# A change to a kernel

A Trainium2 kernel in Tile for eight cores. Each change is traced through the code before it is run; then its result is given, and at the end why.

## The inputs

From the reference program:

~~~python
kernel_name = 'mk_hybrid_d1_jaxref_r8_749510'
~~~

The reference program's inputs, by name, type and shape, before any split over the cores:

~~~text
L0_attn_a_h: bfloat16 [8, 512, 128]
L0_attn_a_Wl: bfloat16 [128, 128]
L0_attn_a_Wr: bfloat16 [128, 128]
L0_attn_a_att_l: bfloat16 [1, 16]
L0_attn_a_att_r: bfloat16 [1, 16]
L0_attn_a_Wf: bfloat16 [128, 128]
L0_attn_a_ln_gamma: bfloat16 [128]
L0_attn_a_ln_beta: bfloat16 [128]
L0_attn_b_Wq: bfloat16 [128, 128]
L0_attn_b_Wk: bfloat16 [128, 128]
L0_attn_b_Wv: bfloat16 [128, 128]
L0_attn_b_Wo: bfloat16 [128, 128]
L0_attn_b_bo: bfloat16 [128]
L0_ffn_router_w: bfloat16 [8, 128]
L0_ffn_w1: bfloat16 [8, 128, 512]
L0_ffn_w2: bfloat16 [8, 512, 128]
~~~

## The kernel

This version passes the check below.

~~~python
import numpy as np
import concourse.bass as bass
from concourse import mybir
F32 = mybir.dt.float32
BF16 = mybir.dt.bfloat16
U32 = mybir.dt.uint32
I32 = mybir.dt.int32
ACT = mybir.ActivationFunctionType
ALU = mybir.AluOpType
AX = mybir.AxisListType
P = 128
EPS = 1e-5
SHIFT, LO, TINY, BIG = 50.0, 1e-30, 1e-37, 1e30
BOUND = ((SHIFT + 81.0) / (128.0 * 8.0 ** -0.5)) ** 8
def input_shard_spec():
    return {"L0_attn_a_h": (("core_a", "core_b", "hbm"), None, None)}
def _consts():
    import ml_dtypes
    bf = ml_dtypes.bfloat16
    p = np.arange(P)
    ident = np.eye(P)
    upper = (p[:, None] < p[None, :]).astype(np.float32)
    incl = upper + ident
    ones = np.ones((P, P))
    block = (p[:, None] // 16 == p[None, :] // 16).astype(np.float32)
    rep16 = (p[:, None] == p[None, :] % 16).astype(np.float32)
    diag = (p[:, None] <= p[None, :]).astype(np.float32)
    off = (p[:, None] > p[None, :]).astype(np.float32)
    sel = (((p[:, None] // 8) % 4) == np.arange(4)[None, :]).astype(np.float32)
    thr = np.broadcast_to(1024.0 * np.arange(9)[None, :], (P, 9))
    iota = np.broadcast_to(np.arange(8.0)[None, :], (P, 8))
    a1 = np.concatenate([ident, block, ones, rep16], 1).astype(bf)
    head = (p[:, None] // 8 == p[None, :] // 8).astype(np.float32)
    a2 = np.concatenate([head, upper, incl, diag, off, -30000.0 * (1 - diag), -30000.0 * (1 - off)], 1).astype(bf)
    f = np.concatenate([sel, thr, iota, np.full((P, 1), EPS), np.ones((P, 1)), ident], 1).astype(np.float32)
    dim = 8
    inv = 1.0 / 10000.0 ** (np.arange(0, dim, 2, dtype=np.float32) / dim)
    fr = np.arange(512, dtype=np.float32)[:, None] * inv[None, :].astype(np.float32)
    emb = np.concatenate([fr, fr], -1)
    cos, sin = np.cos(emb).T, np.sin(emb).T
    sgn = np.where(np.arange(8) < 4, -1.0, 1.0)[:, None]
    cosT = np.tile(cos, (16, 1))
    sinT = np.tile(sin * sgn, (16, 1))
    sc = 8.0 ** -0.5
    cs = np.concatenate([cosT * sc, sinT * sc, cosT, sinT], 1).astype(bf)
    r, e = np.arange(64) // 8, np.arange(64) % 8
    base = np.stack([(e[:, None] < np.arange(8)) | ((e[:, None] == np.arange(8)) & (r[:, None] < k)) for k in range(8)])
    return a1, a2, f, cs, base.astype(np.float32)
def kernel(tc, ins, outs):
    nc = tc.nc
    out = outs[0]
    x_d = ins["L0_attn_a_h"]
    consts = _consts()
    a1_d, a2_d, f_d, cs_d, base_d = (nc.inline_tensor(v, name=f"c_{i}") for i, v in enumerate(consts))
    with (
        tc.sbuf_pool(name="cst", bufs=1) as cst,
        tc.sbuf_pool(name="wk", bufs=2) as wk,
        tc.sbuf_pool(name="hp", bufs=10) as hp,
        tc.psum_pool(name="pb", bufs=2) as pb,
        tc.psum_pool(name="py", bufs=2) as py,
        tc.psum_pool(name="ps", bufs=2) as ps,
    ):
        uid = [0]
        def nm(s):
            uid[0] += 1
            return f"{s}_{uid[0]}"
        def C(shape, dt, name):
            return cst.tile(shape, dt, name=nm(name))
        def B(shape, dt, name):
            return pb.tile(shape, dt, name=nm(name), tag="b")
        def Y(shape, dt, name):
            return py.tile(shape, dt, name=nm(name), tag="y")
        def S(shape, dt, name):
            return ps.tile(shape, dt, name=nm(name), tag="s")
        def load(eng, shape, src, name, dt=BF16):
            t = C(shape, dt, name)
            eng.dma_start(out=t[:], in_=src)
            return t
        nc.scalar.preload_act_table_set("natural_log_exp_and_others")
        x_sb = C([P, 4, P], BF16, "x_sb")
        nc.sync.dma_start(out=x_sb[:].rearrange("p (a b) d -> p a b d", b=2), in_=x_d[0].rearrange("(a p b) d -> p a b d", a=2, b=2))
        wr_raw = load(nc.scalar, [P, P], ins["L0_attn_a_Wr"][:, :], "wr_raw")
        ca = load(nc.sync, [P, 4 * P], a1_d[:, :], "ca")
        ident, block, ones, rep16 = (ca[:, i * P:(i + 1) * P] for i in range(4))
        att16 = load(nc.scalar, [16, 1], ins["L0_attn_a_att_r"][:, :].rearrange("o d -> d o"), "att16")
        wf_raw = load(nc.sync, [P, P], ins["L0_attn_a_Wf"][:, :], "wf_raw")
        cf = load(nc.sync, [P, consts[2].shape[1]], f_d[:, :], "cf", F32)
        sel4, thr, iota, one1 = cf[:, 0:4], cf[:, 4:13], cf[:, 13:21], cf[:, 22:23]
        identf = cf[:, 23:23 + P]
        epsc = C([P, 1], F32, "epsc")
        nc.vector.memset(epsc[:], EPS)
        rw_raw = load(nc.sync, [8, P], ins["L0_ffn_router_w"][:, :], "rw_raw")
        gam = load(nc.sync, [P, P], ins["L0_attn_a_ln_gamma"][:].unsqueeze(0).to_broadcast([P, P]), "gam")
        bet = load(nc.sync, [P, P], ins["L0_attn_a_ln_beta"][:].unsqueeze(0).to_broadcast([P, P]), "bet")
        wq_raw, wk_raw, wv_raw, wo_raw = (load(nc.sync, [P, P], ins["L0_attn_b_" + k][:, :], k) for k in ("Wq", "Wk", "Wv", "Wo"))
        ca2 = load(nc.sync, [P, 7 * P], a2_d[:, :], "ca2")
        w1 = C([P, 8, 512], BF16, "w1")
        w2 = C([P, 8, 4, P], BF16, "w2")
        for n, c in enumerate((0, 4)):
            nc.sync.dma_start(out=w1[:, c:c + 4], in_=ins["L0_ffn_w1"][c:c + 4].rearrange("e d f -> d e f"))
            nc.sync.dma_start(out=w2[:, c:c + 4], in_=ins["L0_ffn_w2"][c:c + 4].rearrange("e (p j) d -> p e j d", j=4))
        head, upper, incl = (ca2[:, i * P:(i + 1) * P] for i in range(3))
        masks, bars = ca2[:, 3 * P:5 * P], ca2[:, 5 * P:7 * P]
        cs = load(nc.sync, [P, 4, 512], cs_d[:, :].rearrange("p (a t) -> p a t", a=4), "cs")
        bo = load(nc.gpsimd, [P, P], ins["L0_attn_b_bo"][:].unsqueeze(0).to_broadcast([P, P]), "bo")
        pid = nc.gpsimd.partition_id()
        before = load(nc.gpsimd, [64, 8], base_d[bass.ds(pid, 1), :, :].rearrange("o p e -> (o p) e"), "before", F32)
        def H(t, a):
            return t[:, 2 * a:2 * a + 2]
        def stats(src, a0, n, mv, by_act=False):
            st = wk.tile([P, 4, 6], F32, name=nm("st"), tag="st")
            for t in range(n):
                nc.vector.bn_stats(st[:, t, :], src[:, a0 + t, :])
            for t in range(n):
                nc.vector.bn_aggr(mv[:, a0 + t, :], st[:, t, :])
            v = mv[:, a0:a0 + n, 1]
            if by_act:
                ln = wk.tile([P, n], F32, name=nm("ln"), tag="ln")
                nc.scalar.activation(ln[:], v, ACT.Ln, bias=epsc[:])
                return nc.scalar.activation(v, ln[:], ACT.Exp, scale=-0.5)
            w = wk.tile([P, n], F32, name=nm("nw_w"), tag="nw_w")
            a = wk.tile([P, n], F32, name=nm("nw_a"), tag="nw_a")
            r = wk.tile([P, n], F32, name=nm("nw_r"), tag="nw_r")
            nc.vector.tensor_scalar(w[:], v, EPS, -0.5, op0=ALU.add, op1=ALU.mult)
            nc.vector.tensor_scalar(r[:].bitcast(I32), w[:].bitcast(I32), -0.5, float(0x5F3759DF - 2**22 - 2**30), op0=ALU.mult, op1=ALU.add)
            for it in range(2):
                for t in range(n):
                    c = slice(t, t + 1)
                    nc.vector.scalar_tensor_tensor(a[:, c], r[:, c], r[:, c], w[:, c], op0=ALU.mult, op1=ALU.mult)
                for t in range(n):
                    c = slice(t, t + 1)
                    nc.vector.scalar_tensor_tensor(v[:, c] if it else r[:, c], a[:, c], 1.5, r[:, c], op0=ALU.add, op1=ALU.mult)
        def normalize(dst, src, mv, a0, n):
            for t in range(a0, a0 + n):
                last = nc.vector.tensor_scalar(dst[:, t, :], src[:, t, :], mv[:, t, 0:1], mv[:, t, 1:2], op0=ALU.subtract, op1=ALU.mult)
            return last
        def transposed(src, name):
            pt = S([P, P], BF16, "pt")
            nc.tensor.transpose(pt[:], src[:], ident)
            w = C([P, P], BF16, name)
            nc.scalar.copy(w[:], pt[:])
            return w
        mv0 = C([P, 4, 2], F32, "mv0")
        stats(x_sb, 0, 4, mv0, by_act=True)
        hn = C([P, 4, P], BF16, "hn")
        normalize(hn, x_sb, mv0, 0, 4)
        WrT = transposed(wr_raw, "WrT")
        attp = S([P, 1], F32, "attp")
        nc.tensor.matmul(attp[:], rep16[0:16, :], att16[:], start=True, stop=True)
        attf = C([P, 1], F32, "attf")
        nc.scalar.copy(attf[:], attp[:])
        Afull = C([P, P], BF16, "Afull")
        nc.scalar.activation(Afull[:], block, ACT.Copy, scale=attf[:, 0:1])
        gp = S([P, P], F32, "gp")
        nc.tensor.matmul(gp[:], wr_raw[:], Afull[:], start=True, stop=True)
        G01 = C([P, P], BF16, "G01")
        nc.scalar.activation(G01[:], gp[:], ACT.Copy, scale=0.01)
        WfT = transposed(wf_raw, "WfT")
        pt = Y([P, 512], BF16, "ptT")
        for t in range(4):
            nc.tensor.transpose(pt[:, t * P:(t + 1) * P], hn[:, t, :], ident)
        hnT = C([P, 512], BF16, "hnT")
        nc.vector.tensor_copy(hnT[:], pt[:])
        frT = Y([P, 512], F32, "frT")
        nc.tensor.matmul(frT[:], WrT[:], hnT[:], start=True, stop=True)
        lk = C([P, 512], BF16, "lk")
        nc.scalar.activation(lk[:], frT[:], ACT.Relu, scale=0.99)
        srT = S([P, 512], F32, "srT")
        nc.tensor.matmul(srT[:], G01[:], hnT[:], start=True, stop=False)
        nc.tensor.matmul(srT[:], Afull[:], lk[:], start=False, stop=True)
        nmax = C([P, 1], F32, "nmax")
        nc.vector.tensor_reduce(nmax[:], srT[:], axis=AX.X, op=ALU.max, negate=True)
        pa = C([P, 512], F32, "pa")
        la = C([P, 1], F32, "la")
        nc.scalar.activation(pa[:], srT[:], ACT.Exp, bias=nmax[:], accum_out=la[:])
        scr = C([P, 512], F32, "scr")
        ctx = C([P, 1], F32, "ctx")
        nc.vector.scalar_tensor_tensor(scr[:], pa[:], 1.0, frT[:], op0=ALU.mult, op1=ALU.mult, accum_out=ctx[:])
        rl = C([P, 1], F32, "rl")
        nc.vector.reciprocal(rl[:], la[:])
        c32 = C([P, 1], F32, "c32")
        chi, clo = C([P, 1], BF16, "chi"), C([P, 1], BF16, "clo")
        nc.vector.tensor_scalar(c32[:], ctx[:], rl[:, 0:1], None, op0=ALU.mult)
        nc.vector.tensor_scalar(chi[:], ctx[:], rl[:, 0:1], None, op0=ALU.mult)
        nc.vector.tensor_tensor(clo[:], c32[:], chi[:], op=ALU.subtract)
        okp = C([P, 1], F32, "okp")
        def rotated(w):
            r = C([P, P], BF16, "rot")
            wv, rv = (t[:].rearrange("p (h u i) -> p h u i", u=2, i=4) for t in (w, r))
            nc.gpsimd.tensor_copy(rv[:, :, 0, :], wv[:, :, 1, :])
            nc.gpsimd.tensor_copy(rv[:, :, 1, :], wv[:, :, 0, :])
            return r
        ws = {}
        g, G = C([P, 2, P], F32, "g"), C([P, 2, P], BF16, "G")
        f = C([P, 2], F32, "f")
        def b_weights():
            for k, raw in (("q", wq_raw), ("ku", wk_raw), ("v", wv_raw), ("o", wo_raw)):
                ws[k] = transposed(raw, "w" + k)
            ws["qr"] = rotated(ws["q"])
            gp = S([P, 2, P], F32, "gp")
            for n, k in enumerate(("q", "ku")):
                nc.tensor.matmul(gp[:, n, :], ws[k][:], ws[k][:], start=True, stop=True)
            nc.scalar.copy(g[:], gp[:])
            nc.gpsimd.tensor_scalar(G[:], g[:], 1e4, -1e4, op0=ALU.min, op1=ALU.max)
            nc.gpsimd.tensor_tensor(G[:], G[:], head.unsqueeze(1).to_broadcast([P, 2, P]), op=ALU.mult)
        def b_norms():
            g2p = S([P, 2, P], F32, "g2p")
            for n in range(2):
                nc.tensor.matmul(g2p[:, n, :], G[:, n, :], G[:, n, :], start=True, stop=True)
            for n in range(2):
                nc.scalar.activation(g[:, n, :], g2p[:, n, :], ACT.Square, accum_out=f[:, n:n + 1])
        def b_bound():
            fb = C([P, 2], BF16, "fb")
            nc.gpsimd.tensor_copy(fb[:], f[:])
            fh_ = S([P, 2], F32, "fhead")
            nc.tensor.matmul(fh_[:], head, fb[:], start=True, stop=True)
            nc.scalar.copy(f[:], fh_[:])
            nc.gpsimd.tensor_scalar(okp[:], f[:, 0:1], f[:, 1:2], BOUND, op0=ALU.mult, op1=ALU.is_le)
        def b_key_weights():
            wk_ok = C([P, P], BF16, "wk_ok")
            nc.gpsimd.tensor_scalar(wk_ok[:], wk_raw[:], okp[:, 0:1], None, op0=ALU.mult)
            ws["k"] = transposed(wk_ok, "wk")
            ws["kr"] = rotated(ws["k"])
        b_weights()
        fh = Y([P, P], F32, "fh")
        nc.tensor.matmul(fh[:], chi[:].to_broadcast([P, P]), WfT[:], start=True, stop=False)
        nc.tensor.matmul(fh[:], clo[:].to_broadcast([P, P]), WfT[:], start=False, stop=True)
        xb = C([P, 4, P], F32, "xb")
        nc.gpsimd.tensor_tensor(xb[:], x_sb[:], bet[:].unsqueeze(1).to_broadcast([P, 4, P]), op=ALU.add)
        y = C([P, 4, P], F32, "y")
        z = C([P, 4, P], F32, "z")
        x1 = C([P, 4, P], F32, "x1")
        mv1 = C([P, 4, 2], F32, "mv1")
        def attn_a_y(a):
            for t in (2 * a, 2 * a + 1):
                nc.vector.scalar_tensor_tensor(y[:, t, :], x_sb[:, t, :], mv0[:, t, 1:2], fh[:], op0=ALU.mult, op1=ALU.add)
        def attn_a_tail(a, by_act):
            stats(y, 2 * a, 2, mv1, by_act)
            for t in (2 * a, 2 * a + 1):
                nc.vector.scalar_tensor_tensor(z[:, t, :], y[:, t, :], mv1[:, t, 0:1], gam[:], op0=ALU.subtract, op1=ALU.mult)
            for t in (2 * a, 2 * a + 1):
                nc.vector.scalar_tensor_tensor(x1[:, t, :], z[:, t, :], mv1[:, t, 1:2], xb[:, t, :], op0=ALU.mult, op1=ALU.add)
        rsum = C([8, 1], F32, "rsum")
        rwc = C([8, P], F32, "rwc")
        rwT = C([P, 8], F32, "rwT")
        def router_weights():
            nc.vector.tensor_reduce(rsum[:], rw_raw[:], axis=AX.X, op=ALU.add)
            nc.vector.tensor_scalar(rsum[:], rsum[:], 1.0 / P, None, op0=ALU.mult)
            nc.vector.tensor_scalar(rwc[:], rw_raw[:], rsum[:, 0:1], None, op0=ALU.subtract)
            ptr = S([P, 8], F32, "ptr")
            nc.tensor.transpose(ptr[:], rwc[:], identf[0:8, 0:8])
            nc.vector.tensor_copy(rwT[:], ptr[:])
        def warm(n):
            w = B([P, 4, 256], F32, "warm")
            for i in range(n):
                nc.tensor.matmul(w[:, i % 4, :], ident, ca[:, 0:256], start=True, stop=True)
        class Moe:
            def __init__(self, x_in, dst):
                self.x_in, self.dst = x_in, dst
                self.mv = C([P, 4, 2], F32, "mv")
                self.xn = C([P, 4, P], BF16, "xn")
                self.xTf = C([P, 4, P], F32, "xTf")
                self.xnT = C([P, 4, P], BF16, "xnT")
                self.top = C([P, 4, 8], F32, "top")
                self.idx = C([P, 4, 8], U32, "idx")
                self.mk = C([P, 4, 2, 8], BF16, "mk")
                self.M = C([P, 4, 8], BF16, "M")
                self.ybf = C([P, 2, 8, 2, P], BF16, "ybf")
                self.D = C([P, 4, 8, P], BF16, "D")
                self.cw = C([P, 4, 8], F32, "cw")
                self.cwb = C([P, 4, 8], BF16, "cwb")
                self.sum = C([P, 4, P], F32, "sum")
            def prep(self, a, by_act=False, fill=False):
                pf = S([P, 2, P], F32, "pf")
                for b in range(2):
                    nc.tensor.transpose(pf[:, b, :], self.x_in[:, 2 * a + b, :], identf)
                self.rstd = stats(self.x_in, 2 * a, 2, self.mv, by_act)
                if fill:
                    warm(8)
                normalize(self.xn, self.x_in, self.mv, 2 * a, 2)
                pt = S([P, 2, P], BF16, "ptx")
                for b in range(2):
                    nc.tensor.transpose(pt[:, b, :], self.xn[:, 2 * a + b, :], ident)
                if fill:
                    warm(2)
                nc.vector.tensor_copy(H(self.xnT, a), pt[:])
                nc.vector.tensor_copy(H(self.xTf, a), pf[:])
            def route(self, a):
                lg = S([P, 2, 8], F32, "lg")
                for b in range(2):
                    nc.tensor.matmul(lg[:, b, :], self.xTf[:, 2 * a + b, :], rwT[:], start=True, stop=True)
                for b in range(2):
                    nc.vector.max(self.top[:, 2 * a + b, :], lg[:, b, :])
                for b in range(2):
                    nc.vector.max_index(self.idx[:, 2 * a + b, :], self.top[:, 2 * a + b, :], lg[:, b, :])
                mk = H(self.mk, a)
                nc.vector.tensor_tensor(mk, H(self.idx, a)[:, :, 0:2].unsqueeze(3).to_broadcast([P, 2, 2, 8]),
                                        iota.unsqueeze(1).unsqueeze(1).to_broadcast([P, 2, 2, 8]), op=ALU.is_equal)
                nc.vector.tensor_tensor(H(self.M, a), mk[:, :, 0, :], mk[:, :, 1, :], op=ALU.add)
            def counts(self, ok=None):
                n = P + (2 if ok is not None else 0)
                M = self.M
                cp = S([8, n], F32, "cp")
                for t in range(4):
                    nc.tensor.matmul(cp[:, 0:P], M[:, t, :], ones, start=t == 0, stop=t == 3, skip_group_check=True)
                if ok is not None:
                    nc.tensor.matmul(cp[:, P:n], ones[:, 0:8], ok, start=True, stop=True, skip_group_check=True)
                cnt = C([8, n], F32, "cnt")
                nc.vector.tensor_copy(cnt[:], cp[:])
                allc = C([64, n], F32, "allc")
                with tc.collective(replica_groups=[list(range(8))], shared_outs=[allc[:]], sems=1) as cc:
                    (recv,) = cc.sems
                    inc = cc.remote_dma_broadcast_einops(allc[:], cnt[:], remote_sem=recv, repeat="R p f -> S (R p) f")
                    cc.wait_inc(recv, inc, acquire=[allc[:]])
                rk = S([P, 2, 2, 8], F32, "rk")
                Mv = M[:].rearrange("p (a b) e -> p a b e", b=2)
                def mm(o, l, r, **kw):
                    nc.tensor.matmul(o, l, r, skip_group_check=True, **kw)
                mm(rk[:], upper, Mv[:, :, 1:2, :].to_broadcast([P, 2, 2, 8]), start=True, stop=False)
                mm(rk[:, :, 0, :], upper, Mv[:, :, 0, :], start=False, stop=False)
                mm(rk[:, :, 1, :], incl, Mv[:, :, 0, :], start=False, stop=False)
                for b in range(2):
                    mm(rk[:, 1, :, :], ones, Mv[:, 0, b:b + 1, :].to_broadcast([P, 2, 8]), start=False, stop=False)
                top, wt = self.top, C([P, 4, 2], F32, "wt")
                nc.vector.tensor_tensor(wt[:, :, 0], top[:, :, 0], top[:, :, 1], op=ALU.subtract)
                nc.vector.tensor_tensor(wt[:, :, 0], wt[:, :, 0], self.mv[:, :, 1], op=ALU.mult)
                nc.scalar.activation(wt[:, :, 0], wt[:, :, 0], ACT.Tanh, scale=0.5)
                nc.vector.tensor_scalar(wt[:, :, 1], wt[:, :, 0], -0.5, 0.5, op0=ALU.mult, op1=ALU.add)
                nc.vector.tensor_scalar(wt[:, :, 0], wt[:, :, 0], 0.5, 0.5, op0=ALU.mult, op1=ALU.add)
                mm(rk[:], allc[:, 0:P], before[:].unsqueeze(1).unsqueeze(1).to_broadcast([64, 2, 2, 8]), start=False, stop=True)
                rk4 = rk[:].rearrange("p a b e -> p (a b) e")
                mkr = C([P, 4, 2, 8], F32, "mkr")
                nc.vector.tensor_tensor(mkr[:], self.mk[:], rk4.unsqueeze(2).to_broadcast([P, 4, 2, 8]), op=ALU.mult)
                pos = C([P, 8], F32, "pos")
                nc.vector.tensor_reduce(pos[:], mkr[:].rearrange("p t k e -> p (t k) e"), axis=AX.X, op=ALU.add)
                ge = C([P, 8, 9], F32, "ge")
                nc.vector.tensor_tensor(ge[:], pos[:].unsqueeze(2).to_broadcast([P, 8, 9]), thr.unsqueeze(1).to_broadcast([P, 8, 9]), op=ALU.is_ge)
                oh = C([P, 8, 8], F32, "oh")
                nc.vector.tensor_tensor(oh[:], ge[:, :, 0:8], ge[:, :, 1:9], op=ALU.subtract)
                nc.vector.tensor_tensor(oh[:], oh[:], wt[:].rearrange("p t k -> p (t k)").unsqueeze(2).to_broadcast([P, 8, 8]), op=ALU.mult)
                ohv = oh[:].rearrange("p (t k) c -> p t k c", k=2)
                nc.vector.tensor_tensor(self.cw[:], ohv[:, :, 0, :], ohv[:, :, 1, :], op=ALU.add)
                nc.vector.tensor_copy(self.cwb[:], self.cw[:])
                return allc
            def up(self, a, c):
                hps = B([P, 4, 256], F32, "hps")
                for j in range(4):
                    nc.tensor.matmul(hps[:, j, :], w1[:, c, j::4], H(self.xnT, a).rearrange("p b q -> p (b q)"), start=True, stop=True)
                ht = hp.tile([P, 4, 2, P], BF16, name=nm("ht"), tag="ht")
                self.last = nc.scalar.activation(ht[:].rearrange("p j b q -> p (j b q)"), hps[:].rearrange("p j q -> p (j q)"), ACT.Gelu)
                return ht
            def down(self, a, c, ht, keep, pool):
                if c >= keep:
                    yp = Y([P, 2, P], F32, "yd")
                else:
                    if c % 2 == 0:
                        self.yp = Y([P, 2, 2, P], F32, "yp")
                    yp = self.yp[:, c % 2]
                for b in range(2):
                    for j in range(4):
                        nc.tensor.matmul(yp[:, b, :], ht[:, j, b, :], w2[:, c, j, :], start=j == 0, stop=j == 3)
                d, s = H(self.dst, a), H(self.sum, a)
                if c >= keep:
                    for b in range(2):
                        nc.vector.scalar_tensor_tensor(d[:, b, :] if c == 7 else s[:, b, :], yp[:, b, :], self.cw[:, 2 * a + b, c:c + 1],
                                                       s[:, b, :], op0=ALU.mult, op1=ALU.add)
                elif c % 2:
                    nc.scalar.copy(self.ybf[:, a, c - 1:c + 1], self.yp[:])
                if c == keep - 1:
                    self.gather(a, keep, d if keep == 8 else s, pool)
            def gather(self, a, n, d, pool):
                D = H(self.D, a)
                for b, lo, hi, eng in pool:
                    eng.tensor_tensor(D[:, b, lo:hi], ident.unsqueeze(1).to_broadcast([P, hi - lo, P]),
                                      self.cwb[:, 2 * a + b, lo:hi].unsqueeze(2).to_broadcast([P, hi - lo, P]), op=ALU.mult)
                acc = S([P, 2, P], F32, "acc")
                for b in range(2):
                    for c in range(n):
                        nc.tensor.matmul(acc[:, b, :], D[:, b, c, :], self.ybf[:, a, c, b, :], start=c == 0, stop=c == n - 1)
                nc.vector.tensor_tensor(d, acc[:], H(self.x_in, a), op=ALU.add)
            def work(self, a, keep, pool):
                return [(lambda c=c: self.up(a, c), lambda ht, c=c: self.down(a, c, ht, keep, pool)) for c in range(8)]
        x2 = C([P, 4, P], F32, "x2")
        xq = C([P, 4, P], BF16, "xq")
        xqT = C([P, 512], BF16, "xqT")
        qk = C([P, 2, 512], BF16, "qk")
        k4 = C([P, 4, 512], BF16, "k4")
        va = C([P, 4, 16, 9], BF16, "va")
        nc.gpsimd.memset(va[:], 1.0)
        shift = C([P, 1], F32, "shift")
        nc.gpsimd.memset(shift[:], -SHIFT)
        tiny = C([1, P], BF16, "tiny")
        nc.gpsimd.memset(tiny[:], TINY)
        sums = C([1, 32, 9], BF16, "sums")
        nc.gpsimd.memset(sums[:], 0.0)
        nc.gpsimd.memset(sums[:, :, 8], 1.0)
        x2b = C([P, 4, P], F32, "x2b")
        mv2 = C([P, 4, 2], F32, "mv2")
        okb = C([P, 2], F32, "okb")
        okh = C([P, 2], BF16, "okh")
        ready = [None]
        def b_qk(a, wk_, wkr_):
            sl = slice(256 * a, 256 * a + 256)
            pa_ = S([P, 2, 256], F32, "qk_a")
            nc.tensor.matmul(pa_[:, 0, :], ws["q"][:], xqT[:, sl], start=True, stop=True)
            nc.tensor.matmul(pa_[:, 1, :], wk_[:], xqT[:, sl], start=True, stop=True)
            t1 = wk.tile([P, 2, 256], BF16, name=nm("t1"), tag="t1")
            nc.vector.tensor_tensor(t1[:], pa_[:], cs[:, 0:4:2, sl], op=ALU.mult)
            pr_ = S([P, 2, 256], F32, "qk_r")
            nc.tensor.matmul(pr_[:, 0, :], ws["qr"][:], xqT[:, sl], start=True, stop=True)
            nc.tensor.matmul(pr_[:, 1, :], wkr_[:], xqT[:, sl], start=True, stop=True)
            t2 = wk.tile([P, 2, 256], BF16, name=nm("t2"), tag="t2")
            nc.vector.tensor_tensor(t2[:], pr_[:], cs[:, 1:4:2, sl], op=ALU.mult)
            nc.vector.tensor_tensor(qk[:, :, sl], t1[:], t2[:], op=ALU.add)
            for i in range(4):
                ready[0] = nc.vector.tensor_scalar(k4[:, i, sl], qk[:, 1, sl], sel4[:, i:i + 1], None, op0=ALU.mult)
        def b_prep(a, by_act=False):
            stats(x2, 2 * a, 2, mv2, by_act)
            normalize(xq, x2, mv2, 2 * a, 2)
            nc.gpsimd.tensor_tensor(H(x2b, a), H(x2, a), bo[:].unsqueeze(1).to_broadcast([P, 2, P]), op=ALU.add)
            pt = S([P, 2, P], BF16, "ptq")
            for b in range(2):
                nc.tensor.transpose(pt[:, b, :], xq[:, 2 * a + b, :], ident)
            sl = slice(256 * a, 256 * a + 256)
            nc.vector.tensor_copy(xqT[:, sl].rearrange("p (q b) -> p b q", b=2), pt[:])
            b_qk(a, ws["k"], ws["kr"])
            vp = S([P, 2, P], F32, "vp")
            for n in range(2):
                nc.tensor.matmul(vp[:, n, :], xqT[:, (2 * a + n) * P:(2 * a + n + 1) * P], ws["v"][:], start=True, stop=True)
            nc.vector.tensor_copy(va[:, 2 * a:2 * a + 2, :, 0:8], vp[:].rearrange("p n (h d) -> p n h d", d=8))
        def new_op():
            op = Y([P, 2, 16, 9], F32, "op")
            nc.tensor.matmul(op[:].rearrange("p n h d -> p (n h d)"), tiny[:], sums[:].rearrange("o h d -> o (h d)"), start=True, stop=False, skip_group_check=True)
            return op
        def b_attend(a, on_pe):
            op = new_op()
            blocks = [(0, 0, 256), (1, 128, 128)] if a == 0 else [(1, 256, 128), (2, 256, 256), (3, 384, 128)]
            units = []
            for j, q0, nq in blocks:
                per = 512 // nq
                banks = [(j, q0, nq, g, range(i, i + per)) for i in range(0, 4, per) for g in range(4)]
                units += [banks[n:n + 2] for n in range(0, len(banks), 2)]
            last = [None]
            def scores(u):
                sp = B([P, 2, 512], F32, "sp")
                j, q0, nq = u[0][:3]
                m0 = q0 - j * P
                barred = units.index(u) in on_pe
                if barred:
                    for b in range(2):
                        nc.tensor.matmul(sp[:, b, :], ident, bars[:, m0:m0 + nq].unsqueeze(1).to_broadcast([P, 512 // nq, nq]),
                                         start=True, stop=False, skip_group_check=True)
                for n in range(len(u[0][4])):
                    for b, (j, q0, nq, g, hs) in enumerate(u):
                        gs = slice(32 * g, 32 * g + 32)
                        nc.tensor.matmul(sp[:, b, n * nq:(n + 1) * nq], k4[gs, hs[n], j * P:(j + 1) * P], qk[gs, 0, q0:q0 + nq],
                                         start=not barred, stop=True, tile_position=(32 * g, 0), skip_group_check=barred)
                pr = hp.tile([P, 2, 512], BF16, name=nm("pr"), tag="ht")
                last[0] = nc.scalar.activation(pr[:].rearrange("p a q -> p (a q)"), sp[:].rearrange("p a q -> p (a q)"), ACT.Exp, bias=shift[:])
                if barred:
                    return pr
                prv = pr[:].rearrange("p a (n q) -> p (a n) q", q=nq)
                with tc.issue_after(ready[0].ins):
                    nc.vector.tensor_tensor(prv, prv, masks[:, m0:m0 + nq].unsqueeze(1).to_broadcast([P, 1024 // nq, nq]), op=ALU.mult)
                return pr
            def values(u, pr):
                for b, (j, q0, nq, g, hs) in enumerate(u):
                    for n, i in enumerate(hs):
                        for q in range(0, nq, P):
                            qb = (q0 + q) // P - 2 * a
                            h = 4 * g + i
                            nc.tensor.matmul(op[:, qb, h, :], pr[:, b, n * nq + q:n * nq + q + P], va[:, j, h, :],
                                             start=False, stop=True, skip_group_check=True)
            stream([(lambda u=u: scores(u), lambda pr, u=u: values(u, pr)) for u in units])
            return op, last[0]
        def b_attend_safe(a):
            op = new_op()
            neg = C([P, 2, P], F32, "neg")
            nc.vector.tensor_scalar(neg[:, 0, :], upper, BIG, -BIG, op0=ALU.mult, op1=ALU.add)
            nc.vector.tensor_scalar(neg[:, 1, :], upper, -BIG, None, op0=ALU.mult)
            for qb in (2 * a, 2 * a + 1):
                k0 = 1 if qb == 0 else 0
                blocks = range(k0, 2)
                for g in range(4):
                    gs = slice(32 * g, 32 * g + 32)
                    sp = B([P, 4, 2, P], F32, "sps")
                    for i in range(4):
                        nc.tensor.matmul(sp[:, i, k0:2, :], qk[gs, 0, qb * P:(qb + 1) * P], k4[gs, i, (qb - 1 + k0) * P:(qb + 1) * P],
                                         start=True, stop=True, tile_position=(32 * g, 0))
                    sm = wk.tile([P, 4, 2, P], F32, name=nm("sm"), tag="sm")
                    nc.vector.tensor_tensor(sm[:, :, k0:2, :], sp[:, :, k0:2, :], neg[:, k0:2, :].unsqueeze(1).to_broadcast([P, 4, 2 - k0, P]), op=ALU.add)
                    mx = wk.tile([P, 4], F32, name=nm("mx"), tag="mx")
                    nc.vector.tensor_reduce(mx[:], sm[:, :, k0:2, :], axis=AX.XY, op=ALU.max, negate=True)
                    pr = hp.tile([P, 4, 2, P], BF16, name=nm("prs"), tag="ht")
                    pt = S([P, 4, 2, P], BF16, "pts")
                    for i in range(4):
                        nc.scalar.activation(pr[:, i, k0:2, :], sm[:, i, k0:2, :], ACT.Exp, bias=mx[:, i:i + 1])
                        for kb in blocks:
                            nc.tensor.transpose(pt[:, i, kb, :], pr[:, i, kb, :], ident)
                    pk = hp.tile([P, 4, 2, P], BF16, name=nm("pks"), tag="ht")
                    nc.vector.tensor_copy(pk[:, :, k0:2, :], pt[:, :, k0:2, :])
                    for i in range(4):
                        for kb in blocks:
                            h = 4 * g + i
                            nc.tensor.matmul(op[:, qb - 2 * a, h, :], pk[:, i, kb, :], va[:, qb - 1 + kb, h, :],
                                             start=False, stop=True, skip_group_check=True)
            return op
        def b_out(a, op, x3, watch):
            rl2 = wk.tile([P, 2, 16], F32, name=nm("rl2"), tag="rl2")
            nc.vector.reciprocal(rl2[:], op[:, :, :, 8])
            ob = wk.tile([P, 2, P], BF16, name=nm("ob"), tag="ob")
            nc.vector.tensor_tensor(ob[:].rearrange("p n (h d) -> p n h d", d=8), op[:, :, :, 0:8], rl2[:].unsqueeze(3).to_broadcast([P, 2, 16, 8]), op=ALU.mult)
            if watch:
                t = wk.tile([P, 2, 16], F32, name=nm("okt"), tag="okt")
                nc.vector.scalar_tensor_tensor(t[:], op[:, :, :, 8], LO, ones[:, 0:32].rearrange("p (n h) -> p n h", n=2), op0=ALU.is_ge, op1=ALU.mult,
                                               accum_out=okb[:, a:a + 1])
                nc.vector.tensor_tensor(okh[:, a:a + 1], okb[:, a:a + 1], okp[:], op=ALU.mult)
            pt = S([P, 2, P], BF16, "pto")
            for n in range(2):
                nc.tensor.transpose(pt[:, n, :], ob[:, n, :], ident)
            obT = wk.tile([P, 256], BF16, name=nm("obT"), tag="obT")
            nc.vector.tensor_copy(obT[:], pt[:].rearrange("p n q -> p (n q)"))
            pp = S([P, 2, P], F32, "pp")
            for b in range(2):
                nc.tensor.matmul(pp[:, b, :], obT[:, b::2], ws["o"][:], start=True, stop=True)
            nc.vector.tensor_tensor(H(x3, a), pp[:], H(x2b, a), op=ALU.add)
        def stream(work, lag=2):
            held = []
            for first, second in work:
                held.append((second, first()))
                if len(held) > lag:
                    f, r = held.pop(0)
                    f(r)
            for f, r in held:
                f(r)
        def store(x4, a):
            every = C([P, 8, 256], BF16, "every")
            with tc.collective(replica_groups=[list(range(8))], shared_outs=[every[:]], sems=1) as cc:
                (recv,) = cc.sems
                inc = cc.remote_dma_broadcast_einops(every[:], H(x4, a).rearrange("p t d -> p (t d)"), remote_sem=recv, repeat="R p f -> S p R f")
                cc.wait_inc(recv, inc, acquire=[every[:]])
            ov = out[:, :, :].rearrange("r (a p b) d -> a p r (b d)", a=2, b=2)[a]
            nc.sync.dma_start(out=ov[:, 0:4], in_=every[:, 0:4, :])
            nc.scalar.dma_start(out=ov[:, 4:8], in_=every[:, 4:8, :])
        m1 = Moe(x1, x2)
        router_weights()
        attn_a_y(0)
        attn_a_tail(0, True)
        m1.prep(0, True, True)
        with tc.issue_after(m1.rstd.ins):
            nc.scalar.preload_act_table_set("gelu_and_others")
            b_norms()
            attn_a_y(1)
            attn_a_tail(1, False)
            m1.prep(1)
            m1.route(0)
            m1.route(1)
            m1.counts()
            b_bound()
            b_key_weights()
            first = ((0, 0, 8, nc.vector), (1, 0, 6, nc.gpsimd), (1, 6, 8, nc.vector))
            stream(m1.work(0, 8, first))
            b_prep(0)
            stream(m1.work(1, 6, ((0, 0, 6, nc.gpsimd), (1, 0, 6, nc.gpsimd))), 1)
        with tc.issue_after(m1.last.ins):
            nc.scalar.preload_act_table_set("natural_log_exp_and_others")
            b_prep(1)
        x3 = C([P, 4, P], F32, "x3")
        x4 = C([P, 4, P], BF16, "x4")
        m2 = Moe(x3, x4)
        with tc.issue_after(m1.last.ins):
            op0, _ = b_attend(0, (0, 1, 2, 3, 4, 5))
            b_out(0, op0, x3, True)
            m2.prep(0, True)
            m2.rstd0 = m2.rstd
            m2.route(0)
            op1, last = b_attend(1, ())
        b_out(1, op1, x3, True)
        m2.prep(1)
        m2.route(1)
        with tc.issue_after(last.ins), tc.issue_after(m2.rstd0.ins):
            nc.scalar.preload_act_table_set("gelu_and_others")
            allc = m2.counts(okh[:])
            fp = S([1, 2], F32, "fp")
            nc.tensor.matmul(fp[:], one1[0:64, :], allc[:, P:P + 2], start=True, stop=True)
            fs = C([1, 1], F32, "fs")
            fl = C([1, 1], I32, "fl")
            nc.vector.tensor_reduce(fs[:], fp[:], axis=AX.X, op=ALU.add)
            nc.vector.tensor_scalar(fl[:], fs[:], 2.0 * 64 * 32 * P - 0.5, None, op0=ALU.is_lt)
            flag = nc.values_load(fl[0:1, 0:1], min_val=0, max_val=1)
            stream(m2.work(0, 8, first))
            store(x4, 0)
            stream(m2.work(1, 6, ((0, 0, 6, nc.vector), (1, 0, 6, nc.gpsimd))), 1)
            store(x4, 1)
        with tc.If(flag > 0):
            x3s = C([P, 4, P], F32, "x3s")
            x4s = C([P, 4, P], BF16, "x4s")
            m3 = Moe(x3s, x4s)
            kur = rotated(ws["ku"])
            for a in range(2):
                b_qk(a, ws["ku"], kur)
                b_out(a, b_attend_safe(a), x3s, False)
                m3.prep(a)
                m3.route(a)
            m3.counts()
            for a in range(2):
                stream(m3.work(a, 8, first))
                store(x4s, a)
~~~

## The check

Each version is built for the chip and then run in the instruction-level simulator with its race detector on. The run must end, and the outputs must be finite and agree with the reference within bounds. A version can fail by a data race, a semaphore race, a deadlock, NaN or inf, wrong values, a read of memory that it has not written, or a refusal by the build. The simulator fills memory that was never written with NaN and refuses most reads of bytes that still belong to an earlier tile. Tile gives a tile its slot at its first write; tiles of one tag take their slots in the order in which the code first writes them, while other ready work may be reordered; a deadlock over slots is found when the kernel is built.

## Change 1, to the kernel above

~~~diff
--- before.py
+++ after.py
@@ -114,22 +114,11 @@
             for t in range(n):
                 nc.vector.bn_aggr(mv[:, a0 + t, :], st[:, t, :])
             v = mv[:, a0:a0 + n, 1]
-            if by_act:
+            if False:
                 ln = wk.tile([P, n], F32, name=nm("ln"), tag="ln")
                 nc.scalar.activation(ln[:], v, ACT.Ln, bias=epsc[:])
                 return nc.scalar.activation(v, ln[:], ACT.Exp, scale=-0.5)
-            w = wk.tile([P, n], F32, name=nm("nw_w"), tag="nw_w")
-            a = wk.tile([P, n], F32, name=nm("nw_a"), tag="nw_a")
-            r = wk.tile([P, n], F32, name=nm("nw_r"), tag="nw_r")
-            nc.vector.tensor_scalar(w[:], v, EPS, -0.5, op0=ALU.add, op1=ALU.mult)
-            nc.vector.tensor_scalar(r[:].bitcast(I32), w[:].bitcast(I32), -0.5, float(0x5F3759DF - 2**22 - 2**30), op0=ALU.mult, op1=ALU.add)
-            for it in range(2):
-                for t in range(n):
-                    c = slice(t, t + 1)
-                    nc.vector.scalar_tensor_tensor(a[:, c], r[:, c], r[:, c], w[:, c], op0=ALU.mult, op1=ALU.mult)
-                for t in range(n):
-                    c = slice(t, t + 1)
-                    nc.vector.scalar_tensor_tensor(v[:, c] if it else r[:, c], a[:, c], 1.5, r[:, c], op0=ALU.add, op1=ALU.mult)
+            return nc.gpsimd.tensor_scalar(v, v, EPS, -0.5, op0=ALU.add, op1=ALU.pow)
         def normalize(dst, src, mv, a0, n):
             for t in range(a0, a0 + n):
                 last = nc.vector.tensor_scalar(dst[:, t, :], src[:, t, :], mv[:, t, 0:1], mv[:, t, 1:2], op0=ALU.subtract, op1=ALU.mult)
~~~

### Trace

**Step 1, inventory.** The diff has one hunk, inside `stats`.
- `if by_act:` becomes `if False:`, so the Ln/Exp pair on ScalarE and the `wk` tag `ln` disappear.
- The Newton block goes, and with it the `wk` tags `nw_w`, `nw_a` and `nw_r`.
- A GpSimd instruction is added: `return nc.gpsimd.tensor_scalar(v, v, EPS, -0.5, op0=ALU.add, op1=ALU.pow)`. It works in place on `v = mv[:, a0:a0 + n, 1]`, which is fp32 in SBUF with n = 4 or 2.
- The return value changes. Every call now returns a GpSimd instruction, where some returned a ScalarE one and the rest returned None. `m1.rstd` and `m2.rstd0` are read from it.
- No PSUM bank and no explicit semaphore is touched.

**Step 2, is the operand legal on GpSimd?** `mv0`, `mv1`, `mv2` and `Moe.mv` all come from `C`, which is `cst`, an SBUF pool. The Trainium skill's rule that GpSimd cannot reach PSUM is therefore not met. The shape is [128, 4] or [128, 2] with an element step of 2 (8 bytes), the dtype is fp32 on both sides, and starts are 4-byte aligned. The partition count is 128 from dim 0. Two immediates with two ops on this engine already appear in `nc.gpsimd.tensor_scalar(G[:], g[:], 1e4, -1e4, ...)`. Whether `ALU.pow` is accepted on GpSimd is not stated in the Trainium skill, so a small risk of refusal remains open.

**Step 3, does the expression match the two it replaces?** The old ScalarE path is exp(-0.5 · ln(v + EPS)), since `epsc` is memset to `EPS`. The old Newton path converges to (v + EPS)^-0.5: w = -0.5(v + EPS), and r ← (r·r·w + 1.5)·r. The new one adds EPS, then raises to -0.5, with the operands in the order op0 then op1. For v = 1 that gives about 0.999995. For v = 0 it gives about 316. Variance is not negative, so the base is at least about 1e-5 and no NaN arises. The result is also no coarser than two Newton steps or the ScalarE table, so routing decisions should move no further from the reference.

**Step 4, who writes `v` before the new read?** In the first call, `stats(x_sb, 0, 4, mv0, by_act=True)`, `bn_stats` fills `st[:, t, :]` for t = 0..3. Then `nc.vector.bn_aggr(mv[:, a0 + t, :], st[:, t, :])` writes both columns for t = 0..3. The new instruction reads column 1 of exactly those four. In the call with a0 = 2, n = 2, it reads t = 2, 3, both written. No byte is read unwritten. In-place use is element for element at identical addresses, so each core touches only its own 16 partitions and no earlier element is needed.

**Step 5, are the new cross-engine edges ordered?** VectorE writes `mv`, GpSimd rewrites it, and VectorE reads it as `mv[:, t, 1:2]` in `normalize`, in `attn_a_tail` and in `attn_a_y`. `counts` reads `self.mv[:, :, 1]` too. All are plain tile accesses with no critical section around them, and the framework tracks RAW and WAW on tiles and emits the semaphores. The `mv` half for a = 1 is written while half 0 may be read, but those bytes are disjoint. The skill's warning that a GpSimd instruction may read stale data another Q7 core wrote does not bite, because nothing here crosses partitions. No race follows.

**Step 6, do the users of the return value still work?** `self.rstd = stats(...)` and then `tc.issue_after(m1.rstd.ins)`. The object is what `tensor_scalar` returns; `ready[0] = nc.vector.tensor_scalar(...)` is used as `ready[0].ins`, so `.ins` exists on such a result. `m1.prep(1)` overwrites `m1.rstd` inside the block, but the context was entered with the earlier value. `m2.rstd0 = m2.rstd` is taken before `m2.prep(1)`. Both names hold an instruction.

**Step 7, could the moved edges close a cycle?** `issue_after` adds edges only from instructions on the engine of `ins`. That engine is now GpSimd, so in the first block the gathers, `G`, `fb`, `okp`, `wk_ok`, `rotated` copies and `x2b` queue behind the a = 0 rstd. All those traced inside the block come after it, and the rstd depends on `y`, `fh`, `ctx` and `x1`, all traced earlier. `b_weights()`, which makes `G`, is traced before the block and gets no edge. Edges run from later to earlier only. The second block is alike: `m2.rstd0` precedes `m2.counts`, and a collective's ready signals are exempt. No cycle forms.

**Step 8, what does ScalarE lose?** The first `preload_act_table_set("gelu_and_others")` now has no ScalarE edge from `m1.rstd`. Could it be issued before the `pa` Exp, leaving Exp with the wrong set? That reordering is conceivable. The Trainium skill warns that a missing function gives wrong values without a fault, but says a compiler pass puts a load before each activation that needs one. The code leans on this as well: `b_attend_safe` uses Exp after the gelu preload with no preload of its own. The cost is extra loads. The second gelu preload keeps `last.ins`, a ScalarE Exp, and the return to the exp set keeps `m1.last.ins`. Values are unaffected.

**Step 9, slots.** Removed tags free `wk` space. `st` still rotates over 2 buffers: its writers are `bn_stats` and its readers `bn_aggr`, both VectorE, and its release does not wait on GpSimd. `S`, `B` and `Y` tags are written in the same order as before. In `prep`, `pf` takes an `s` slot before `stats` and is released by the `xTf` copy. `ptx` takes the second, and needs `normalize`, hence the GpSimd result. That result needs only `bn_aggr`, not any further `s` slot, so the wait ends. For `m2.prep(0)`, GpSimd may still hold gather work from `m1`, but that work waits on `cwb`, which is earlier. No slot cycle appears.

**Step 10, weighing.** Nothing certain was found. The riskiest access is the in-place GpSimd rewrite of `mv[..., 1]` between `bn_aggr` and `normalize`; it is closed by tile dependency tracking on `v` being both output and input. What remains is acceptance of `pow` on GpSimd (a refusal) and, less likely, the freed table preload (wrong values). The forecast is that the version passes.

Verdict before the run: it passes the check (chance of passing: 84 in 100).

### Result

The version was refused by the build.

~~~text
AssertionError: tensor_scalar on nc.gpsimd: op0=add and op1=pow must each be one of bypass, add, subtract, mult, max, min, is_equal, is_gt, is_ge, is_le, is_lt, the Pool engine's TENSOR_SCALAR op set (neuron-cc: NCC_IXCG966 "Instruction engine check failed (Pool)"; a bit-vector op pair is a Vector-engine-only form there, NCC_IBIR766). not_equal and the bit-vector ops run on nc.vector.tensor_scalar; divide, pow, mod and abs_max on neither engine's tensor_scalar
~~~

## Trying a fix

The message refuses `nc.gpsimd.tensor_scalar` with op0=add and op1=pow: pow is outside the Pool set and is on neither engine's tensor_scalar. The line is the new `return nc.gpsimd.tensor_scalar(v, v, EPS, -0.5, ...)`, the refusal that steps 2 and 10 left open. It needs (v + EPS)^-0.5 from listed operations.

~~~diff
--- before.py
+++ after.py
@@ -119,5 +119,15 @@
                 nc.scalar.activation(ln[:], v, ACT.Ln, bias=epsc[:])
                 return nc.scalar.activation(v, ln[:], ACT.Exp, scale=-0.5)
-            return nc.gpsimd.tensor_scalar(v, v, EPS, -0.5, op0=ALU.add, op1=ALU.pow)
+            w = wk.tile([P, n], F32, name=nm("nw_w"), tag="nw_w")
+            a = wk.tile([P, n], F32, name=nm("nw_a"), tag="nw_a")
+            r = wk.tile([P, n], F32, name=nm("nw_r"), tag="nw_r")
+            nc.gpsimd.tensor_scalar(w[:], v, EPS, -0.5, op0=ALU.add, op1=ALU.mult)
+            nc.vector.tensor_scalar(r[:].bitcast(I32), w[:].bitcast(I32), -0.5, float(0x5F3759DF - 2**22 - 2**30), op0=ALU.mult, op1=ALU.add)
+            for it in range(2):
+                nc.gpsimd.tensor_tensor(a[:], r[:], r[:], op=ALU.mult)
+                nc.gpsimd.tensor_tensor(a[:], a[:], w[:], op=ALU.mult)
+                nc.gpsimd.tensor_scalar(a[:], a[:], 1.5, None, op0=ALU.add)
+                rstd = nc.gpsimd.tensor_tensor(v if it else r[:], a[:], r[:], op=ALU.mult)
+            return rstd
         def normalize(dst, src, mv, a0, n):
             for t in range(a0, a0 + n):
~~~

Only add and mult remain, both in the Pool set; the integer seed is the original VectorE line. Two Newton steps leave a relative error near 5e-6, and every call still returns the GpSimd instruction that writes `v`. Three tiny `wk` tags return, in two buffers each. The main risk is a second fault that the refusal hid: the first gelu preload is no longer held on ScalarE, or the edges now on GpSimd reorder something badly. A pass is likelier. Chance of passing: 83 in 100.

The patched version passed the check.

The pass confirms that the build accepts the patched `stats` and that its values stay within bounds; it does not measure the forecast's error near 5e-6, and the patched version was not run on a chip. The patch cures the fault. It gives up the single GpSimd instruction: each call now takes nine on GpSimd plus the VectorE seed between them. No other printed line uses `pow`.

## Why change 1 failed

The deciding rule comes from the build's message: `tensor_scalar` on `nc.gpsimd` takes only an op pair drawn from its printed list. The pair is judged by itself; legal shapes, dtypes and values do not help. Before change 1, `stats` asked for no power: it used Ln and Exp on ScalarE, or a VectorE Newton loop built from add and mult.

On a chip. The build refuses this version, so no program exists and nothing reaches a chip.

The trace in hindsight. Step 2 went wrong. It wrote that "Two immediates with two ops on this engine already appear in `nc.gpsimd.tensor_scalar(G[:], g[:], 1e4, -1e4, ...)`", which shows the form but not the op: that pair is min and max. Acceptance of `pow` was then left as "a small risk of refusal", and the whole forecast stood at 84 in 100.

The printed code gave a hint, though not a proof. Every GpSimd `tensor_scalar` in the kernel before change 1 uses only min, max, mult or is_le, and no instruction there uses `pow`.

Step 3's claim that the result is "no coarser" than the older forms rests on no printed accuracy figure for `pow`, and no run tested it. Step 7 contradicts itself on `G`: it lists `G` among the work that queues behind the a = 0 rstd, but `b_weights()` makes `G` before the block, so it gets no edge, as the step's later sentence says; nothing failed by this. In step 8 the lost ScalarE edge is real, and the patched version still lacks it and passed, so it did not make the check fail.

To carry over. When a change brings an ALU op to `nc.gpsimd.tensor_scalar` that no call of it in the kernel uses, check each op of the pair against the Pool op set: `pow` is outside it, and by the message `nc.vector.tensor_scalar` does not take it either; a call that shows the same form with other ops proves nothing about it.
